# A change to a kernel

A Trainium2 kernel in raw Bass. Each change is traced through the code before it is run; then its result is given, and at the end why.

## The inputs

The reference program's inputs, by name, type and shape:

~~~text
x: float32 [3125, 64]
src: int32 [100000]
dst: int32 [100000]
edge_weight: float32 [100000]
L1_gnn_W_self: float32 [64, 64]
L1_gnn_b_self: float32 [64]
L1_gnn_W_neigh: float32 [64, 64]
L1_gnn_b_neigh: float32 [64]
L2_gnn_Wxz: float32 [3, 64, 64]
L2_gnn_bxz: float32 [64]
L2_gnn_Whz: float32 [3, 64, 64]
L2_gnn_bhz: float32 [64]
L2_gnn_Wxr: float32 [3, 64, 64]
L2_gnn_bxr: float32 [64]
L2_gnn_Whr: float32 [3, 64, 64]
L2_gnn_bhr: float32 [64]
L2_gnn_Wxh: float32 [3, 64, 64]
L2_gnn_bxh: float32 [64]
L2_gnn_Whh: float32 [3, 64, 64]
L2_gnn_bhh: float32 [64]
L3_gnn_qTrans: float32 [64, 64]
L3_gnn_kTrans: float32 [64, 64]
L3_gnn_vTrans: float32 [64, 64]
~~~

## The kernel

This version passes the check below. Parts that the changes do not touch are left out, as marked.

~~~python
from contextlib import ExitStack
import concourse.bass as bass
from concourse import mybir
P = 128
N = 3125
D = 64
E = 100000
HEADS = 4
HD = D // HEADS
T = -(-N // P)
NR = T * P
LAST = N - (T - 1) * P
G = 10
GE = G * P
NG = -(-E // GE)
ECP = NG * G
FULL = E // GE
REST = (E - FULL * GE) // G
CELLS = NR * NR
TILE_CELLS = NR * P
LANDED = 16 * G
ZEROED_AHEAD = 4
LOAD_EVERY = 2
LOADS_FROM = T - ZEROED_AHEAD
assert NG % 2 and LOADS_FROM + LOAD_EVERY * (T - 1) <= NG
PAD = NR - 1
BANK = 512
CHUNKS = [(c, min(BANK, NR - c)) for c in range(0, NR, BANK)]
PAIRS = T // 2
NPROP = 6
KEPT = 5
STREAMED = T - KEPT
# ... lines 33 to 35 left out
RING = 5
VW = 32
# ... lines 38 to 47 left out
def gnn_layers(nc, x, src, dst, edge_weight, W_self, b_self, W_neigh, b_neigh,
               Wxz, bxz, bhz, Wxh, bxh, bhh, qTrans, kTrans, vTrans, out):
    with ExitStack() as ctx:
        def sb(name, shape, dt, c=ctx):
            return c.enter_context(nc.sbuf_tensor(name, shape, dt))
        table = nc.dram_tensor("table", [CELLS + GE, 2], F32, kind="Internal").ap()
        keys_dram = nc.dram_tensor("keys_dram", [NG, P * G], F32, kind="Internal").ap()
        weights_dram = nc.dram_tensor("weights_dram", [NR, NR], F32, kind="Internal").ap()
# ... lines 56 to 61 stand in the diff
            "deg_out": sb("deg_out", [P, T], F32),
            "w_self": sb("w_self", [D + 1, D], F32),
# ... lines 64 to 70 left out
        with ExitStack() as c:
            build_matrices(nc, c, k, sb, table, keys_dram, weights_dram, counts_dram, x, src, dst, edge_weight,
                           W_self, b_self, W_neigh, b_neigh, Wxz, bxz, bhz, Wxh, bxh, bhh, qTrans, kTrans, vTrans)
        with ExitStack() as c:
            propagating_layers(nc, c, k, sb, weights_dram, counts_dram)
        with ExitStack() as c:
            attention_layer(nc, c, k, sb, counts_dram, out)
def build_matrices(nc, c, k, sb, table, keys_dram, weights_dram, counts_dram, x, src, dst, edge_weight,
                   W_self, b_self, W_neigh, b_neigh, Wxz, bxz, bhz, Wxh, bxh, bhh, qTrans, kTrans, vTrans):
    def sem(name):
        return c.enter_context(nc.semaphore(name))
    ZEROS = 2 * NR // 4
    src_i, dst_i = sb("src_i", [P, ECP], I32, c), sb("dst_i", [P, ECP], I32, c)
    w_e = sb("w_e", [P, ECP], F32, c)
    partition = sb("partition", [P, G], F32, c)
    keys = sb("keys", [P, ECP], F32, c)
# ... lines 87 to 93 stand in the diff
    zero_bf = sb("zero_bf", [1, P], BF16, c)
    ones_f = sb("ones_f", [P, P], F32, c)
# ... lines 96 to 102 left out
    schedule = sb("schedule", [1, 2, T], F32, c)
    load_at = sb("load_at", [1, T + 1], F32, c)
# ... lines 105 to 111 stand in the diff
    is_row, is_tile = sb("is_row", [P, 2, G, P], BF16, c), sb("is_tile", [P, 2, G, T], BF16, c)
    first_rel = sb("first_rel", [P, 2, G], F32, c)
    cell = sb("cell", [P, 2, G], U32, c)
    amount = sb("amount", [P, 2, G, 2], F32, c)
    cells = sb("cells", [P, T, P, 2], F32, c)
    w_tile, c_tile = sb("w_tile", [P, 2, T, P], F32, c), sb("c_tile", [P, 2, T, P], F32, c)
    deg_parts = sb("deg_parts", [P, T, T], F32, c)
    neigh_in = sb("neigh_in", [D, 2, D], F32, c)
    self_in = sb("self_in", [D, D], F32, c)
    bias_in = sb("bias_in", [D + 1, 3 * D], F32, c)
# ... lines 122 to 129 stand in the diff
    dve_step, pool_step, turned_copied = sem("dve_step"), sem("pool_step"), sem("turned_copied")
    keys_ready, keys_stored = sem("keys_ready"), sem("keys_stored")
    extremes_ready, extremes_turned = sem("extremes_ready"), sem("extremes_turned")
    needs_ready, group_started = sem("needs_ready"), sem("group_started")
    row_landed = [sem(f"row_landed{b}") for b in range(2)]
    compared, equal_ready = sem("compared"), sem("equal_ready")
    totals_ready, cells_ready = sem("totals_ready"), sem("cells_ready")
    scattered, group_taken = sem("scattered"), sem("group_taken")
# ... lines 138 to 156 stand in the diff
                     (self_in[:], W_self), (neigh_in[:, 0], W_neigh), (neigh_in[:, 1], W_neigh),
                     (k["qk"][:, 0:D], qTrans), (k["qk"][:, D:2 * D], kTrans), (k["v"][:], vTrans)]
            for g, w in enumerate((Wxz, Wxh)):
                cols = slice(g * D, (g + 1) * D)
                small += [(k["cheb0"][0:D, cols], w[0]), (cheb2_in[:, cols], w[2])]
                for half in range(2):
                    rows = slice(half * D, (half + 1) * D)
                    small += [(k["cheb1"][rows, cols], w[1]), (k["cheb2"][rows, cols], w[2])]
            for to, frm in small:
                sp.dma_start(to, frm).then_inc(small_landed, 16)
            row = slice(D, D + 1)
            for to, frm in ((k["w_self"][row, :], b_self), (bias_in[row, 0:D], b_neigh),
                            (k["cheb0"][row, 0:D], bxz), (bias_in[row, D:2 * D], bhz),
                            (k["cheb0"][row, D:2 * D], bxh), (bias_in[row, 2 * D:3 * D], bhh)):
                sp.dma_start(to, frm.rearrange("(a f) -> a f", a=1)).then_inc(small_landed, 16)
            sp.wait_ge(keys_ready, 1)
            sp.dma_start(keys_dram.rearrange("g (p j) -> p g j", j=G),
                         keys[:].rearrange("p (g j) -> p g j", j=G)).then_inc(keys_stored, 16)
            sp.wait_ge(keys_stored, 16)
            def load_row(g, b):
                sp.dma_start(key_row[:, b, :], keys_dram[bass.ds(g, 1), :].to_broadcast([P, GE])
                             ).then_inc(row_landed[b], 16)
            for b in range(2):
                load_row(b, b)
            with sp.Fori(1, NG // 2) as i:
                for b in range(2):
                    sp.wait_ge(compared, 2 * i - 1 + b)
                    load_row(2 * i + b, b)
            sp.wait_ge(compared, NG - 2)
            load_row(NG - 1, 0)
# ... lines 187 to 192 stand in the diff
            def zero_tile(t):
                for quarter in range(4):
                    cols = slice(quarter * ZEROS, (quarter + 1) * ZEROS)
                    act.dma_start(blocks[bass.ds(t, 1), :, cols].rearrange("a p c -> (a p) c"), zeros[:]
                                  ).then_inc(quarter_zeroed, 16)
                act.wait_ge(quarter_zeroed, 64 * t + 64)
                act.sem_inc(tiles_zeroed, 1)
            for t in range(2):
                zero_tile(t)
            act.wait_ge(turned_ready, 1)
            nc.scalar.copy(k["w_neigh"][:], turned[:, 0, 0:D]).then_inc(turned_copied, 1)
            nc.scalar.copy(k["w_self"][0:D, :], turned[0:D, 0, D:2 * D]).then_inc(turned_copied, 1)
            act.wait_ge(needs_ready, 4)
            for t in range(2, ZEROED_AHEAD):
                zero_tile(t)
            with act.Fori(ZEROED_AHEAD, T) as t:
                start = act.value_load(zero_need[0:1, bass.ds(t, 1)], min_val=1, max_val=T)
                act.wait_ge(group_started, start)
                zero_tile(t)
            whole = table[0:CELLS].rearrange("(d s p c) two -> d p s (c two)", d=T, p=P, c=P)
            for b in range(2):
                act.sem_inc(stored[b], 32)
            def load(t):
                need = act.value_load(load_need[0:1, bass.ds(t, 1)], min_val=LANDED, max_val=LANDED * NG)
                act.wait_ge(scattered, need)
                act.dma_start(cells[:].rearrange("p s c two -> p s (c two)"),
                              whole[bass.ds(t, 1)].rearrange("a p s c -> (a p) s c")).then_inc(cells_landed, 16)
            def split(t, b, n):
                act.wait_ge(cells_landed, 16 * t + 16)
                act.wait_ge(stored[b], 32 * n + 32)
                for s in range(T):
                    ins = nc.scalar.activation(w_tile[:, b, s], cells[:, s, :, 0], ACT.Copy,
                                               accum_out=deg_parts[:, s, bass.ds(t, 1)])
                ins.then_inc(w_split, 1)
                nc.scalar.copy(c_tile[:, b], cells[:, :, :, 1]).then_inc(c_split, 1)
            def store(t, b):
                start = act.value_load(store_need[0:1, bass.ds(t, 1)], min_val=LANDED, max_val=LANDED * NG)
                act.wait_ge(scattered, start)
# ... lines 231 to 250 stand in the diff
            steps = [0]
            def link(ins):
                steps[0] += 1
                ins.then_inc(dve_step, 1)
                dve.wait_ge(dve_step, steps[0])
            nc.vector.memset(src_i[:], PAD).then_inc(edges_cleared, 1)
            nc.vector.memset(dst_i[:], PAD).then_inc(edges_cleared, 1)
            nc.vector.memset(w_e[:], 0.0).then_inc(edges_cleared, 1)
            nc.vector.memset(zeros[:], 0.0).then_inc(zeros_ready, 1)
            nc.vector.memset(k["x"][:, T - 1, :], 0.0).then_inc(small_cleared, 1)
            nc.vector.memset(ones_bf[:], 1.0).then_inc(small_cleared, 1)
# ... lines 262 to 269 stand in the diff
                                           ).then_inc(keys_ready, 1)
            dve.wait_ge(keys_ready, 1)
            link(nc.vector.tensor_scalar(dst_i[:], dst_i[:], P - 1, None, ALU.bitwise_and))
# ... lines 273 to 278 stand in the diff
            link(nc.vector.tensor_tensor(w_e[:], w_e[:], parts[:, :, 1], ALU.subtract))
            link(nc.vector.tensor_copy(parts[:, :, 2], w_e[:]))
# ... lines 281 to 287 stand in the diff
            dve.wait_ge(pool_step, 8)
            nc.vector.tensor_scalar(uses[:, 1], tiles_iota[0:NG, :], group_extremes[:, 0:1], group_less[0:NG, :],
# ... lines 290 to 293 left out
            nc.vector.tensor_scalar(zeroed_need[:], turned[0:1, 1, 0:NG], 1.0, None, ALU.add).then_inc(needs_ready, 1)
# ... lines 295 to 297 left out
            link(nc.vector.tensor_scalar(schedule[:, 0], tiles_iota[0:1, :], float(LOAD_EVERY * LANDED),
                                         float(LOADS_FROM * LANDED), ALU.mult, ALU.add))
            link(nc.vector.tensor_scalar(schedule[:, 1], tiles_iota[0:1, :], float(1 - ZEROED_AHEAD), None, ALU.add))
            link(nc.vector.memset(load_at[:, T:T + 1], float(NG * LANDED)))
# ... lines 302 to 307 stand in the diff
                                           ALU.add, ALU.min).then_inc(needs_ready, 1)
            def compare(g, b, landed):
                dve.wait_ge(row_landed[b], landed)
                for j in range(G):
                    ins = nc.vector.tensor_scalar(equal[b][:, j * GE:(j + 1) * GE], key_row[:, b, :],
                                                  keys[:, bass.ds(g * G + j, 1)], None, ALU.is_equal)
                ins.then_inc(compared, 1)
                edges = bass.ds(g * G, G)
                nc.vector.tensor_copy(parts_g[:, b], parts[:, edges, :])
                nc.vector.tensor_tensor(keys_rel[:, b], keys[:, edges], dummy[:], ALU.subtract)
                nc.vector.tensor_tensor(is_row[:, b], rows_iota[:].unsqueeze(1).to_broadcast([P, G, P]),
                                        dst_i[:, edges].unsqueeze(2).to_broadcast([P, G, P]), ALU.is_equal)
# ... lines 320 to 322 left out
                diagonal = equal[b][:].rearrange("p (j r) -> p j r", j=G)[:, :, 0:GE:G]
# ... lines 324 to 326 left out
            def choose_cells(g, b):
                dve.wait_ge(totals_ready, g + 1)
                sums = totals[:, b, 0:8 * G].rearrange("p (j c) -> p j c", c=8)
                nc.vector.scalar_tensor_tensor(first_rel[:, b], sums[:, :, 4], 0.0, keys_rel[:, b],
                                               ALU.is_equal, ALU.mult).then_inc(firsts_ready, 1)
                dve.wait_ge(firsts_ready, g + 1)
                nc.vector.tensor_reduce(amount[:, b, :, 0], sums[:, :, 0:3], AX.X, ALU.add)
                nc.vector.tensor_copy(amount[:, b, :, 1], sums[:, :, 3]).then_inc(totals_free, 1)
                nc.vector.tensor_tensor(cell[:, b], first_rel[:, b], dummy[:], ALU.add).then_inc(cells_ready, 1)
# ... lines 336 to 339 left out
            with dve.Fori(1, NG // 2) as i:
# ... lines 341 to 350 left out
            row = slice(D, D + 1)
            link(nc.vector.tensor_tensor(k["cheb0"][0:D, :], k["cheb0"][0:D, :], cheb2_in[:], ALU.subtract))
            link(nc.vector.tensor_scalar(k["cheb2"][:], k["cheb2"][:], 2.0, None, ALU.mult))
# ... lines 354 to 360 stand in the diff
            pe.wait_ge(small_landed, 16 * SMALL)
# ... lines 362 to 369 left out
            for n in range(2):
                ins = nc.tensor.transpose(turned[0:T, 1, (n + 1) * P:(n + 1) * P + NG], uses[:, n],
                                          k["ident"][0:NG, 0:NG])
            ins.then_inc(extremes_turned, 1)
            pe.wait_ge(extremes_ready, 3)
            pe.wait_ge(needs_ready, 1)
            for n in range(2):
                ins = nc.tensor.matmul(turned[0:1, 1, n * P:n * P + T], tile_uses[:, n:n + 1], k["ident"][0:T, 0:T],
                                       start=True, stop=True, skip_group_check=True)
            ins.then_inc(extremes_turned, 1)
            nc.tensor.matmul(degrees[:, 0:T], zero_bf[:], zero_bf[:, 0:T], start=True, stop=False, skip_group_check=True)
            def add_up(g, b):
                pe.wait_ge(totals_free, g + 1)
                pe.wait_ge(equal_ready, g + 1)
                by_column = equal[b][:, 0:G * GE].rearrange("p (j q m) -> p j m q", j=G, m=G)
# ... lines 385 to 395 stand in the diff
                ins.then_inc(totals_ready, 1)
            with pe.Fori(0, NG // 2) as i:
# ... lines 398 to 401 left out
        def _(pool):
# ... lines 403 to 416 left out
            nc.gpsimd.iota(landed_count[:], pattern=[[1, 1]], base=LANDED, channel_multiplier=LANDED,
# ... lines 418 to 426 left out
            pool.wait_ge(needs_ready, 4)
            pool.wait_ge(dummies_zeroed, 16)
            def scatter(g, b):
# ... lines 430 to 433 left out
                for j in range(G):
                    nc.gpsimd.indirect_dma_start(
                        out=table, out_offset=bass.IndirectOffsetOnAxis(ap=cell[:, b, j:j + 1], axis=0),
                        in_=amount[:, b, j, :], in_offset=None, compute_op=ALU.add).then_inc(scattered, 16)
# ... lines 438 to 440 left out
            pool.wait_ge(scattered, LANDED)
            scatter(1, 1)
            with pool.Fori(1, NG // 2) as i:
                for b in range(2):
                    pool.wait_ge(cells_ready, 2 * i + b + 1)
                    pool.wait_ge(scattered, (2 * i + b) * LANDED)
                    scatter(2 * i + b, b)
            pool.wait_ge(cells_ready, NG)
            pool.wait_ge(scattered, (NG - 1) * LANDED)
            scatter(NG - 1, 0)
            pool.wait_ge(scattered, LANDED * NG)
def layer_norm(nc, dve, link, x, h, centred, stat, var_ready, std_ready, layer):
    whole = [P, T, D]
    link(nc.vector.tensor_reduce(stat[:, 0], x[:], AX.X, ALU.add))
    link(nc.vector.tensor_scalar(stat[:, 0], stat[:, 0], 1.0 / D, None, ALU.mult))
    link(nc.vector.tensor_tensor(centred[:], x[:], stat[:, 0].unsqueeze(2).to_broadcast(whole), ALU.subtract))
    link(nc.vector.tensor_tensor(h[:], centred[:], centred[:], ALU.mult))
    link(nc.vector.tensor_reduce(stat[:, 1], h[:], AX.X, ALU.add))
    nc.vector.tensor_scalar(stat[:, 1], stat[:, 1], 1.0 / D, EPS, ALU.mult, ALU.add).then_inc(var_ready, 1)
    dve.wait_ge(std_ready, layer + 1)
    link(nc.vector.reciprocal(stat[:, 0], stat[:, 2]))
    link(nc.vector.tensor_tensor(centred[:], centred[:], stat[:, 0].unsqueeze(2).to_broadcast(whole), ALU.mult))
    link(nc.vector.tensor_scalar(h[:], centred[:], 0.0, None, ALU.max))
def propagating_layers(nc, c, k, sb, weights_dram, counts_dram):
# ... lines 465 to 472 stand in the diff
    y_t = sb("y_t", [P, 2, NR], F32, c)
    tiles = sb("tiles", [P, 2, 2, NR], F32, c)
    resident = sb("resident", [P, KEPT, NR], F32, c)
# ... lines 476 to 479 left out
    banks = c.enter_context(nc.psum_tensor("banks", [P, 8, BANK], F32))
# ... lines 481 to 483 left out
    order = {name: n for n, name in enumerate(stages)}
    banks_filled, banks_read = sem("banks_filled"), sem("banks_read")
    consts_set, dve_step = sem("consts_set"), sem("dve_step_c")
    var_ready, std_ready = sem("var_ready"), sem("std_ready")
# ... lines 488 to 494 left out
    resident_landed, resident_used = sem("resident_landed"), sem("resident_used")
    USES = STREAMED // 4
    with nc.Block() as block:
        @block.sync
# ... lines 499 to 515 stand in the diff
                act.wait_ge(var_ready, layer + 1)
                nc.scalar.activation(stat[:, 2], stat[:, 1], ACT.Sqrt).then_inc(std_ready, 1)
            def copy_banks(stage, to, rows):
                act.wait_ge(banks_filled, order[stage] + 1)
                for n, (c0, w) in enumerate(CHUNKS):
                    ins = nc.scalar.copy(to[rows, c0:c0 + w], banks[rows, n, 0:w])
                ins.then_inc(banks_read, 1)
            def feed(prop):
                act.wait_ge(xs_ready, prop + 1)
                with act.Fori(0, USES) as i:
                    for b in range(2):
                        act.wait_ge(slot_free[b][1], USES * prop + i + 1)
                        nc.scalar.copy(xs_pair[:, b], xs[:, bass.ds(4 * i + 2 * b, 2), :]).then_inc(pair_ready[b], 1)
# ... lines 529 to 541 stand in the diff
            act.wait_ge(gate_ready, 1)
            nc.scalar.activation(tmp[:], gate[:, :, 0:D], ACT.Sigmoid, scale=-1.0).then_inc(gate_done, 1)
            nc.scalar.activation(h[:], gate[:, :, D:2 * D], ACT.Tanh).then_inc(gate_done, 1)
        @block.vector
        def _(dve):
            steps = [0]
            def link(ins):
                steps[0] += 1
                ins.then_inc(dve_step, 1)
                dve.wait_ge(dve_step, steps[0])
            def nodes_of(stage, width=D, bank=0):
                dve.wait_ge(banks_filled, order[stage] + 1)
                return flat[:, bank * BANK:bank * BANK + T * width].rearrange("p (t f) -> p t f", f=width)
# ... lines 555 to 561 stand in the diff
            link(nc.vector.tensor_tensor(clipped[:, 1], clipped[:, 1], scale[:, INV], ALU.max))
            nc.vector.tensor_scalar(clipped[:, 0], k["deg_in"][:], 1.0, None, ALU.max).then_inc(deg_ready, 1)
# ... lines 564 to 567 left out
            link(nc.vector.tensor_tensor(scale[:, DIS], scale[:, DIS], scale[:, ROOT], ALU.mult))
            link(nc.vector.tensor_scalar(scale[:, NDIS], scale[:, DIS], -1.0, None, ALU.mult))
# ... lines 570 to 577 stand in the diff
                    nc.vector.tensor_tensor(xs[:], y, per_node(TWICE), ALU.mult).then_inc(xs_ready, 1)
                nc.vector.tensor_tensor(tmp[:], y, per_node(DINV), ALU.mult).then_inc(banks_read, 1)
# ... lines 580 to 586 stand in the diff
            link(nc.vector.tensor_tensor(x[:], own, x[:], ALU.add))
# ... lines 588 to 594 stand in the diff
            nc.vector.tensor_tensor(xs[:], y, per_node(TWICE), ALU.mult).then_inc(banks_read, 1)
            dve.wait_ge(banks_read, order["nodes4"] + 1)
# ... lines 597 to 601 left out
            nc.vector.tensor_tensor(gate[:], gate[:], own, ALU.add).then_inc(gate_ready, 1)
            dve.wait_ge(gate_done, 2)
            link(nc.vector.tensor_tensor(acc[:], tmp[:], h[:], ALU.mult))
            link(nc.vector.tensor_tensor(x[:], x[:], acc[:], ALU.add))
        @block.tensor
        def _(pe):
# ... lines 608 to 610 left out
            def product(prop, turn=None):
                begin(f"sums{prop}")
                for n, (c0, w) in enumerate(CHUNKS):
                    nc.tensor.matmul(banks[:, n, 0:w], zero_row[:, 0:P], zero_row[:, 0:w], start=True, stop=False,
                                     skip_group_check=True)
                def add(half, n, c0, w, features, tile):
                    return nc.tensor.matmul(banks[half * D:half * D + D, n, 0:w], features, tile[:, c0:c0 + w],
                                            start=False, stop=True, skip_group_check=True)
                def streamed(i):
                    for b in range(2):
                        pe.wait_ge(pair_ready[b], USES * prop + i + 1)
                        for f in range(2):
                            pe.wait_ge(tiles_landed[b][f], 16 * USES * prop + 16 * i + 16)
                            for n in range(ENDS[f], ENDS[f + 1]):
                                for half in range(2):
                                    ins = add(half, n, *CHUNKS[n], xs_pair[:, b, half], tiles[:, b, half])
                            ins.then_inc(slot_free[b][f], 1)
                for t in range(0, KEPT, 2):
                    streamed(t // 2)
                    if t == 0:
                        pe.wait_ge(resident_landed, 16 * (prop // 3 + 1))
                    for n, (c0, w) in enumerate(CHUNKS):
                        for half in range(min(2, KEPT - t)):
                            ins = add(half, n, c0, w, xs[:, STREAMED + t + half], resident[:, t + half])
                ins.then_inc(resident_used, 1)
                with pe.Fori(-(-KEPT // 2), USES) as i:
                    streamed(i)
                pe.wait_ge(slot_free[1][1], USES * prop + USES + 1)
                nc.tensor.matmul(banks[0:1, 7, 0:1], zero_row[:, 0:1], zero_row[:, 0:1], start=True, stop=True,
                                 skip_group_check=True).then_inc(banks_filled, 1)
            def by_nodes(stage, terms, width, bank=0, last=True):
                for t in range(T):
                    to = flat[:, bank * BANK + t * width:bank * BANK + (t + 1) * width]
                    for n, (lhs, rhs) in enumerate(terms):
                        ins = nc.tensor.matmul(to, lhs[:, t * P:(t + 1) * P], rhs, start=(n == 0),
                                               stop=(n == len(terms) - 1), skip_group_check=True)
                if last:
                    ins.then_inc(banks_filled, 1)
            def turn(layer, ready):
                begin(f"turn{layer}")
                pe.wait_ge(xs_ready, ready)
                for t in range(T):
                    ins = nc.tensor.transpose(flat[0:D, t * P:(t + 1) * P], h[:, t, :], k["ident"][:])
                ins.then_inc(banks_filled, 1)
# ... lines 655 to 661 stand in the diff
                by_nodes(f"nodes{prop}", [(y_t[:, 0], k["fold"][:])], D)
            turn(1, 4)
            product(3)
            begin("linear3")
            by_nodes("linear3", [(h_t, k["w_self"][:])], D, last=False)
# ... lines 667 to 675 left out
            by_nodes("gate_self", [(h_t, k["cheb0"][:])], 2 * D)
def attention_layer(nc, c, k, sb, counts_dram, out):
    def sem(name):
# ... lines 679 to 686 stand in the diff
    q6, k6 = sb("q6", [NPART * HD, HEADS, NR], BF16, c), sb("k6", [NPART * HD, HEADS, NR], BF16, c)
    v_all = sb("v_all", [P, T, HEADS, VW], F32, c)
# ... lines 689 to 695 left out
    banks = c.enter_context(nc.psum_tensor("banks_d", [P, 8, BANK], F32))
# ... lines 697 to 699 left out
    dve_step, consts_set = sem("dve_step_d"), sem("consts_set_d")
    var_ready, std_ready = sem("var_ready_d"), sem("std_ready_d")
# ... lines 702 to 713 left out
    USES = T // RING
    def over_tiles(eng, c_reg, body):
        with eng.Fori(0, T // RING) as i:
            for j in range(RING):
                body(RING * i + j, j, c_reg * USES + i, c_reg * T + RING * i + j)
    def over_chunks(eng, chunk):
        with eng.Fori(0, SC) as ci:
            chunk(ci, 4)
        chunk(SC, T - 4 * SC)
    low, high = slice(0, 2), slice(2, 4)
    LOOPED = (T - 2) // RING * RING
    with nc.Block() as block:
        @block.sync
        def _(sp):
            for n in range(3):
                sp.wait_ge(parts_ready, n + 1)
                sp.dma_start(parts_dram[n].rearrange("w h d n -> (w h d) n"), part[:, n]).then_inc(parts_stored, 16)
            sp.wait_ge(parts_stored, 48)
            for n in range(NPART):
                rows = slice(n * HD, (n + 1) * HD)
                sp.dma_start(q6[rows], parts_dram[QPART[n], 0].rearrange("h d n -> d h n")).then_inc(rows_placed, 16)
                sp.dma_start(k6[rows], parts_dram[KPART[n], 1].rearrange("h d n -> d h n")).then_inc(rows_placed, 16)
            blocks = counts_dram.rearrange("(s p) d -> p s d", p=P)
            def chunk(ci, width):
                def load(t, j, n, u):
                    sp.wait_ge(counts_turned, u + 1)
                    sp.dma_start(count[:, j, 0:width], blocks[:, bass.ds(4 * ci, width), bass.ds(t * P, P)]
                                 ).then_inc(count_landed[j], 16)
                over_tiles(sp, ci, load)
            over_chunks(sp, chunk)
            sp.wait_ge(out_ready, 1)
            sp.dma_start(out[0:(T - 1) * P].rearrange("(t p) f -> p t f", p=P), tmp[:, 0:T - 1]).then_inc(out_stored, 16)
            sp.dma_start(out[(T - 1) * P:N], tmp[0:LAST, T - 1]).then_inc(out_stored, 16)
            sp.wait_ge(out_stored, 32)
        @block.scalar
        def _(act):
            act.wait_ge(var_ready, 1)
            nc.scalar.activation(stat[:, 2], stat[:, 1], ACT.Sqrt).then_inc(std_ready, 1)
            act.wait_ge(turned, 1)
            for n, (c0, w) in enumerate(CHUNKS):
                nc.scalar.copy(h_t[:, c0:c0 + w], banks[0:D, n, 0:w]).then_inc(h_t_ready, 1)
            for n, (c0, w) in enumerate(CHUNKS):
                act.wait_ge(qk_ready, n + 1)
                ins = nc.scalar.copy(qk_t[:, c0:c0 + w], banks[:, n, 0:w])
            ins.then_inc(qk_copied, 1)
            act.wait_ge(consts_set, 2)
            nc.scalar.activation(stat[:, 0, 0:1], shift[:, 1:2], ACT.Exp)
            for f in range(2):
                act.sem_inc(scores_read[f], 1)
            def chunk(ci, width):
                W = width * P
# ... lines 765 to 777 left out
        def _(dve):
            steps = [0]
            def link(ins):
                steps[0] += 1
                ins.then_inc(dve_step, 1)
                dve.wait_ge(dve_step, steps[0])
            layer_norm(nc, dve, link, x, h, tmp, stat, var_ready, std_ready, 0)
            dve.sem_inc(h_ready, 1)
            nc.vector.memset(zero_row[:], 0.0).then_inc(consts_set, 1)
            nc.vector.memset(shift[:, 0:1], CLIP)
            nc.vector.memset(shift[:, 1:2], -CLIP).then_inc(consts_set, 1)
# ... lines 789 to 801 left out
            def weigher(ci, width):
                W = width * P
# ... lines 804 to 815 left out
                def turn(i, first):
                    for j in range(first, RING):
                        weigh(RING * i + j, j, ci * USES + i, ci * T + RING * i + j)
# ... lines 819 to 821 left out
                def first():
                    weigh(0, 0, ci * USES, ci * T)
                def others():
                    turn(0, 1)
                    with dve.Fori(1, USES) as i:
# ... lines 827 to 835 left out
            with dve.Fori(0, SC - 1) as ci:
# ... lines 837 to 841 left out
            link(nc.vector.tensor_scalar(den[:], o[:, :, :, HD], 1e-8, None, ALU.add))
            link(nc.vector.reciprocal(den[:], den[:]))
            link(nc.vector.tensor_tensor(tmp[:].rearrange("p t (h f) -> p (t h) f", h=HEADS),
# ... lines 845 to 847 left out
            nc.vector.tensor_tensor(tmp[:], tmp[:], x[:], ALU.add).then_inc(out_ready, 1)
        @block.tensor
        def _(pe):
            pe.wait_ge(h_ready, 1)
            for t in range(T):
                ins = nc.tensor.transpose(flat[0:D, t * P:(t + 1) * P], h[:, t, :], k["ident"][:])
            ins.then_inc(turned, 1)
            for n, (c0, w) in enumerate(CHUNKS):
                pe.wait_ge(h_t_ready, n + 1)
                nc.tensor.matmul(banks[:, n, 0:w], k["qk"][:], h_t[:, c0:c0 + w], start=True, stop=True
                                 ).then_inc(qk_ready, 1)
            pe.wait_ge(qk_copied, 1)
            for t in range(T):
                ins = nc.tensor.matmul(flat[:, t * D:(t + 1) * D], h_t[:, t * P:(t + 1) * P], k["v"][:], start=True,
                                       stop=True, skip_group_check=True)
            ins.then_inc(v_made, 1)
            pe.wait_ge(v_copied, 1)
            pe.wait_ge(consts_set, 2)
# ... lines 866 to 868 left out
            def steps(ci, width):
                W = width * P
                def score(t, j, n, u):
                    for hd in range(HEADS):
# ... lines 873 to 875 left out
                        ins = nc.tensor.matmul(scores[:, hd, 0:W], k6[:, hd, bass.ds(t * P, P)],
                                               q6[:, hd, bass.ds(ci * BANK, W)], start=True, stop=True)
                        if hd % 2:
                            ins.then_inc(scored[f], 1)
                    pe.wait_ge(count_landed[j], 16 * n + 16)
                    pe.wait_ge(weighted, u + 1)
                    for s in range(width):
                        ins = nc.tensor.transpose(count_t[j % 3][:, s * P:(s + 1) * P], count[:, j, s, :], k["ident"][:])
                    ins.then_inc(counts_turned, 1)
                def add_values(j, u):
                    pe.wait_ge(weighted, u + 3)
                    for hd in range(HEADS):
                        ins = nc.tensor.matmul(acc[hd * VW:(hd + 1) * VW, 0:W], v_tile[:, j, hd * VW:(hd + 1) * VW],
                                               att[:, j, hd, 0:W], start=False, stop=True, skip_group_check=True)
                    ins.then_inc(values_added, 1)
                def step(t, j, n):
                    score(t, j, ci * USES + n, ci * T + t)
                    add_values((j - 2) % RING, ci * T + t - 2)
                def scores_of(t):
                    score(t, t, ci * USES, ci * T + t)
                def tiles():
                    pe.wait_ge(acc_read, ci + 1)
                    nc.tensor.matmul(acc[:, 0:W], zero_row[:, 0:P], zero_row[:, 0:W], start=True, stop=False,
                                     skip_group_check=True)
# ... lines 900 to 923 left out
            for t in range(T):
                ins = nc.tensor.transpose(flat[:, t * P:(t + 1) * P], o_t[:, t * P:(t + 1) * P], k["ident"][:])
            ins.then_inc(nodes_ready, 1)
# ... lines 927 to 944 left out
~~~

## The check

Each version is built for the chip and then run in the instruction-level simulator with its race detector on. The run must end, and the outputs must be finite and agree with the reference within bounds. A version can fail by a data race, a semaphore race, a deadlock, NaN or inf, wrong values, a read of memory that it has not written, or a refusal by the build. The simulator fills memory that was never written with NaN and refuses most reads of bytes that still belong to an earlier tile.

## Change 1, to the kernel above

~~~diff
--- before.py
+++ after.py
@@ -56,6 +56,8 @@
         counts_dram = nc.dram_tensor("counts_dram", [NR, NR], F32, kind="Internal").ap()
         k = {
             "x": sb("x_nodes", [P, T, D], F32),
+            "h": sb("h", [P, T, D], F32),
+            "stat": sb("stat", [P, 3, T], F32),
             "ident": sb("ident", [P, P], F32),
             "fold": sb("fold", [P, D], F32),
             "deg_in": sb("deg_in", [P, T], F32),
@@ -87,7 +89,7 @@
     keys_rel = sb("keys_rel", [P, 2, G], F32, c)
     dst_tile = sb("dst_tile", [P, ECP], I32, c)
     dummy = sb("dummy_cell", [P, G], F32, c)
-    parts = sb("parts", [P, ECP, 10], BF16, c)
+    parts = sb("parts", [P, ECP, 5], BF16, c)
     zeros = sb("zeros", [P, ZEROS], F32, c)
     earlier = sb("earlier", [P, P], BF16, c)
     ones_bf = sb("ones_bf", [P, P], BF16, c)
@@ -105,7 +107,7 @@
     zeroed_need = sb("zeroed_need", [1, NG], I32, c)
     zero_need, load_need = sb("zero_need", [1, T], I32, c), sb("load_need", [1, T], I32, c)
     store_need = sb("store_need", [1, T], I32, c)
-    parts_g = sb("parts_g", [P, 2, G, 10], BF16, c)
+    parts_g = sb("parts_g", [P, 2, G, 5], BF16, c)
     key_row = sb("key_row", [P, 2, GE], F32, c)
     equal = [sb(f"equal{b}", [P, G * (GE + 1)], BF16, c) for b in range(2)]
     equal_earlier = sb("equal_earlier", [P, 2, G, P], BF16, c)
@@ -122,8 +124,10 @@
     cheb2_in = sb("cheb2_in", [D, 2 * D], F32, c)
     totals = c.enter_context(nc.psum_tensor("totals", [P, 2, BANK], F32))
     turned = c.enter_context(nc.psum_tensor("turned", [P, 2, BANK], F32))
+    centred = key_row[:].rearrange("p b r -> p (b r)")[:, 0:T * D].rearrange("p (t f) -> p t f", f=D)
     degrees = c.enter_context(nc.psum_tensor("degrees", [P, BANK], F32))
     edges_cleared, edges_landed = sem("edges_cleared"), sem("edges_landed")
+    weights_landed = sem("weights_landed")
     zeros_ready, dummies_zeroed, tiles_zeroed = sem("zeros_ready"), sem("dummies_zeroed"), sem("tiles_zeroed")
     quarter_zeroed = sem("quarter_zeroed")
     small_cleared, small_landed = sem("small_cleared"), sem("small_landed")
@@ -138,19 +142,20 @@
     turned_ready = sem("turned_ready")
     firsts_ready, totals_free = sem("firsts_ready"), sem("totals_free")
     cells_landed, w_split, c_split = sem("cells_landed"), sem("w_split"), sem("c_split")
+    var_ready, std_ready = sem("var_ready_a"), sem("std_ready_a")
     stored = [sem(f"tiles_stored{b}") for b in range(2)]
-    def edge_dmas(sp, tile, dram):
+    def edge_dmas(sp, tile, dram, landed):
         sp.dma_start(tile[:, 0:FULL * G].rearrange("p (g j) -> p g j", j=G),
-                     dram[0:FULL * GE].rearrange("(g p j) -> p g j", p=P, j=G)).then_inc(edges_landed, 16)
+                     dram[0:FULL * GE].rearrange("(g p j) -> p g j", p=P, j=G)).then_inc(landed, 16)
         sp.dma_start(tile[0:REST, FULL * G:ECP],
-                     dram[FULL * GE:E].rearrange("(p j) -> p j", j=G)).then_inc(edges_landed, 16)
+                     dram[FULL * GE:E].rearrange("(p j) -> p j", j=G)).then_inc(landed, 16)
     with nc.Block() as block:
         @block.sync
         def _(sp):
             sp.wait_ge(edges_cleared, 3)
-            edge_dmas(sp, src_i, src)
-            edge_dmas(sp, dst_i, dst)
-            edge_dmas(sp, w_e, edge_weight)
+            edge_dmas(sp, src_i, src, edges_landed)
+            edge_dmas(sp, dst_i, dst, edges_landed)
+            edge_dmas(sp, w_e, edge_weight, weights_landed)
             sp.wait_ge(small_cleared, 3)
             small = [(k["x"][:, 0:T - 1, :], x[0:(T - 1) * P].rearrange("(t p) f -> p t f", p=P)),
                      (k["x"][0:LAST, T - 1, :], x[(T - 1) * P:N]),
@@ -187,6 +192,7 @@
         @block.scalar
         def _(act):
             act.wait_ge(zeros_ready, 1)
+            act.wait_ge(row_landed[1], 16)
             blocks = table[0:CELLS].rearrange("(t p c) two -> t p (c two)", p=P, c=NR)
             act.dma_start(table[CELLS:CELLS + GE].rearrange("(p j) two -> p (j two)", p=P),
                           zeros[:, 0:2 * G]).then_inc(dummies_zeroed, 16)
@@ -231,20 +237,44 @@
                 for matrix, tile in ((weights_dram, w_tile), (counts_dram, c_tile)):
                     act.dma_start(matrix.rearrange("(s p) d -> p s d", p=P)[:, :, bass.ds(t * P, P)], tile[:, b]
                                   ).then_inc(stored[b], 16)
+            def split_done(t):
+                act.wait_ge(w_split, t + 1)
+                act.wait_ge(c_split, t + 1)
             load(0)
             split(0, 0, 0)
-            with act.Fori(0, PAIRS) as i:
+            with act.Fori(0, PAIRS - 1) as i:
                 for b in range(2):
                     t = 2 * i + b
-                    act.wait_ge(w_split, t + 1)
-                    act.wait_ge(c_split, t + 1)
+                    split_done(t)
                     load(t + 1)
                     store(t, b)
                     split(t + 1, 1 - b, i + b)
-            act.wait_ge(w_split, T)
-            act.wait_ge(c_split, T)
-            store(T - 1, 0)
-            act.wait_ge(stored[0], 32 * (PAIRS + 2))
+            split_done(T - 3)
+            load(T - 2)
+            store(T - 3, 0)
+            split(T - 2, 1, PAIRS - 1)
+            split_done(T - 2)
+            store(T - 2, 1)
+            act.wait_ge(scattered, LANDED * NG)
+            halves = (slice(0, PAIRS), slice(PAIRS, T))
+            for half in halves:
+                act.dma_start(cells[:, half].rearrange("p s c two -> p s (c two)"),
+                              whole[T - 1, :, half]).then_inc(cells_landed, 16)
+            act.wait_ge(stored[0], 32 * PAIRS + 32)
+            for f, half in enumerate(halves):
+                act.wait_ge(cells_landed, 16 * (T + f))
+                for s in range(half.start, half.stop):
+                    ins = nc.scalar.activation(w_tile[:, 0, s], cells[:, s, :, 0], ACT.Copy,
+                                               accum_out=deg_parts[:, s, T - 1:T])
+                ins.then_inc(w_split, 1)
+                nc.scalar.copy(c_tile[:, 0, half], cells[:, half, :, 1]).then_inc(c_split, 1)
+                split_done(T - 1 + f)
+                for matrix, tile in ((weights_dram, w_tile), (counts_dram, c_tile)):
+                    act.dma_start(matrix.rearrange("(s p) d -> p s d", p=P)[:, half, (T - 1) * P:T * P], tile[:, 0, half]
+                                  ).then_inc(stored[0], 16)
+            act.wait_ge(var_ready, 1)
+            nc.scalar.activation(k["stat"][:, 2], k["stat"][:, 1], ACT.Sqrt).then_inc(std_ready, 1)
+            act.wait_ge(stored[0], 32 * (PAIRS + 3))
             act.wait_ge(stored[1], 32 * (PAIRS + 1))
         @block.vector
         def _(dve):
@@ -262,8 +292,7 @@
             nc.vector.memset(zero_bf[:], 0.0).then_inc(small_cleared, 1)
             link(nc.vector.memset(ones_f[:], 1.0))
             link(nc.vector.memset(parts[:, :, 4:5], 1.0))
-            link(nc.vector.memset(parts[:, :, 9:10], 0.0))
-            dve.wait_ge(edges_landed, 16 * 6)
+            dve.wait_ge(edges_landed, 16 * 4)
             link(nc.vector.tensor_scalar(dst_tile[:], dst_i[:], P.bit_length() - 1, None, ALU.logical_shift_right))
             link(nc.vector.scalar_tensor_tensor(keys[:], src_i[:], float(P), dst_i[:], ALU.mult, ALU.add))
             nc.vector.scalar_tensor_tensor(keys[:], dst_tile[:], float(TILE_CELLS - P), keys[:], ALU.mult, ALU.add
@@ -273,6 +302,7 @@
             of_groups = dst_tile[:].rearrange("p (g j) -> p g j", j=G)
             nc.vector.tensor_reduce(extremes[:, 0], of_groups, AX.X, ALU.max)
             nc.vector.tensor_reduce(extremes[:, 1], of_groups, AX.X, ALU.min).then_inc(extremes_ready, 1)
+            dve.wait_ge(weights_landed, 16 * 2)
             link(nc.vector.tensor_copy(parts[:, :, 0], w_e[:]))
             link(nc.vector.tensor_tensor(w_e[:], w_e[:], parts[:, :, 0], ALU.subtract))
             link(nc.vector.tensor_copy(parts[:, :, 1], w_e[:]))
@@ -281,7 +311,6 @@
             dve.wait_ge(pool_step, 2)
             link(nc.vector.memset(parts[:, 0:FULL * G, 3:4], 1.0))
             link(nc.vector.tensor_scalar(parts[:, FULL * G:ECP, 3], partition[:], float(REST), None, ALU.is_lt))
-            link(nc.vector.tensor_copy(parts[:, :, 5:9], parts[:, :, 0:4]))
             dve.wait_ge(extremes_turned, 1)
             nc.vector.tensor_reduce(group_extremes[:, 0:1], turned[0:NG, 1, 0:P], AX.X, ALU.max)
             link(nc.vector.tensor_reduce(group_extremes[:, 1:2], turned[0:NG, 1, P:2 * P], AX.X, ALU.min))
@@ -302,6 +331,8 @@
             dve.wait_ge(extremes_turned, 3)
             link(nc.vector.tensor_tensor(load_at[:, 0:T], turned[0:1, 1, 0:T], schedule[:, 0], ALU.max))
             nc.vector.tensor_copy(load_need[:], load_at[:, 0:T]).then_inc(needs_ready, 1)
+            dve.wait_ge(needs_ready, 2)
+            link(nc.vector.tensor_scalar(load_at[:, T - 1:T], load_at[:, T - 1:T], float(-2 * LANDED), None, ALU.add))
             nc.vector.tensor_scalar(store_need[:], load_at[:, 1:T + 1], float(LANDED), float(NG * LANDED),
                                     ALU.add, ALU.min).then_inc(needs_ready, 1)
             nc.vector.scalar_tensor_tensor(zero_need[:], turned[0:1, 1, P:P + T], float(NG + 1), schedule[:, 1],
@@ -354,7 +385,8 @@
             link(nc.vector.tensor_tensor(k["w_self"][row, :], k["w_self"][row, :], bias_in[row, 0:D], ALU.add))
             link(nc.vector.tensor_tensor(k["cheb0"][row, :], k["cheb0"][row, :], bias_in[row, D:3 * D], ALU.add))
             link(nc.vector.tensor_copy(k["deg_in"][:], degrees[:, 0:T]))
-            dve.wait_ge(w_split, T)
+            layer_norm(nc, dve, link, k["x"], k["h"], centred, k["stat"], var_ready, std_ready, 0)
+            dve.wait_ge(w_split, T + 1)
             link(nc.vector.tensor_reduce(k["deg_out"][:], deg_parts[:], AX.X, ALU.add))
         @block.tensor
         def _(pe):
@@ -385,11 +417,11 @@
                 for m in range(G):
                     sums = totals[:, b, 8 * m:8 * m + 5]
                     for j in range(G):
-                        flagged = 0 if j < m else 5
-                        nc.tensor.matmul(sums, by_column[:, j, m, :], parts_g[:, b, j, flagged:flagged + 5],
-                                         start=(j == 0), stop=False, skip_group_check=True)
+                        cols = 5 if j < m else 4
+                        nc.tensor.matmul(sums[:, 0:cols], by_column[:, j, m, :], parts_g[:, b, j, 0:cols],
+                                         start=(j == 0), stop=(j == G - 1), skip_group_check=True)
                     nc.tensor.matmul(sums[:, 4:5], equal_earlier[:, b, m, :], ones_bf[:, 0:1],
-                                     start=False, stop=True, skip_group_check=True)
+                                     start=(m == 0), stop=True, skip_group_check=True)
                 for j in range(G):
                     ins = nc.tensor.matmul(degrees[:, 0:T], is_row[:, b, j, :], is_tile[:, b, j, :], start=False,
                                            stop=True, skip_group_check=True)
@@ -465,8 +497,8 @@
     def sem(name):
         return c.enter_context(nc.semaphore(name))
     x = k["x"]
-    h, xs, tmp = sb("h", [P, T, D], F32, c), sb("xs", [P, T, D], F32, c), sb("tmp", [P, T, D], F32, c)
-    stat = sb("stat", [P, 3, T], F32, c)
+    h, stat = k["h"], k["stat"]
+    xs, tmp = sb("xs", [P, T, D], F32, c), sb("tmp", [P, T, D], F32, c)
     acc = sb("acc", [P, T, D], F32, c)
     gate = sb("gate", [P, T, 2 * D], F32, c)
     h_t = sb("h_t", [D + 1, NR], F32, c)
@@ -499,17 +531,20 @@
         def _(sp):
             for prop in range(NPROP):
                 matrix = (counts_dram if prop < 3 else weights_dram).rearrange("(t p) d -> p t d", p=P)
-                if prop in (0, 3):
-                    if prop:
-                        sp.wait_ge(resident_used, prop)
-                    sp.dma_start(resident[:], matrix[:, STREAMED:T, :]).then_inc(resident_landed, 16)
-                with sp.Fori(0, USES) as i:
+                def stream(i):
                     for b in range(2):
                         for f in range(2):
                             cols = slice(CHUNKS[ENDS[f]][0], sum(CHUNKS[ENDS[f + 1] - 1]))
                             sp.wait_ge(slot_free[b][f], USES * prop + i + 1)
                             sp.dma_start(tiles[:, b, :, cols], matrix[:, bass.ds(4 * i + 2 * b, 2), cols]
                                          ).then_inc(tiles_landed[b][f], 16)
+                stream(0)
+                if prop in (0, 3):
+                    if prop:
+                        sp.wait_ge(resident_used, prop)
+                    sp.dma_start(resident[:], matrix[:, STREAMED:T, :]).then_inc(resident_landed, 16)
+                with sp.Fori(1, USES) as i:
+                    stream(i)
         @block.scalar
         def _(act):
             def root(layer):
@@ -529,13 +564,12 @@
                 copy_banks(f"sums{prop}", y_t[:, 1 if prop == 5 else 0], slice(0, P))
             act.wait_ge(deg_ready, 1)
             nc.scalar.activation(scale[:, DINV:DIS + 1], clipped[:], ACT.Sqrt).then_inc(root_ready, 1)
-            root(0)
             for prop in range(3):
                 feed(prop)
-            root(1)
+            root(0)
             copy_banks("turn1", h_t, slice(0, D))
             feed(3)
-            root(2)
+            root(1)
             copy_banks("turn2", h_t, slice(0, D))
             feed(4)
             feed(5)
@@ -555,7 +589,6 @@
             def per_node(n, width=D):
                 return scale[:, n].unsqueeze(2).to_broadcast([P, T, width])
             nc.vector.memset(zero_row[:], 0.0).then_inc(consts_set, 1)
-            nc.vector.memset(h_t[D:D + 1, :], 1.0).then_inc(consts_set, 1)
             link(nc.vector.tensor_scalar(scale[:, ROOT], k["deg_out"][:], 0.0, None, ALU.is_gt))
             link(nc.vector.tensor_tensor(clipped[:, 1], k["deg_out"][:], scale[:, ROOT], ALU.mult))
             link(nc.vector.tensor_scalar(scale[:, INV], scale[:, ROOT], -1.0, 1.0, ALU.mult, ALU.add))
@@ -570,8 +603,8 @@
             link(nc.vector.tensor_scalar(scale[:, ROOT], k["deg_in"][:], 0.0, None, ALU.is_gt))
             link(nc.vector.tensor_tensor(scale[:, DINV], scale[:, DINV], scale[:, ROOT], ALU.mult))
             link(nc.vector.tensor_tensor(scale[:, TWICE], scale[:, DINV], scale[:, DINV], ALU.mult))
-            layer_norm(nc, dve, link, x, h, tmp, stat, var_ready, std_ready, 0)
             nc.vector.tensor_tensor(xs[:], h[:], per_node(DINV), ALU.mult).then_inc(xs_ready, 1)
+            link(nc.vector.memset(h_t[D:D + 1, :], 1.0))
             for prop in range(3):
                 y = nodes_of(f"nodes{prop}")
                 if prop < 2:
@@ -580,7 +613,7 @@
                 dve.wait_ge(banks_read, order[f"nodes{prop}"] + 1)
                 link(nc.vector.tensor_tensor(acc[:], acc[:] if prop else h[:], tmp[:], ALU.add))
             link(nc.vector.scalar_tensor_tensor(x[:], acc[:], 0.25, x[:], ALU.mult, ALU.add))
-            layer_norm(nc, dve, link, x, h, tmp, stat, var_ready, std_ready, 1)
+            layer_norm(nc, dve, link, x, h, tmp, stat, var_ready, std_ready, 0)
             nc.vector.tensor_copy(xs[:], h[:]).then_inc(xs_ready, 1)
             own = nodes_of("linear3", bank=0)
             near = nodes_of("linear3", bank=4)
@@ -588,7 +621,7 @@
             nc.vector.tensor_tensor(tmp[:], near, per_node(INV), ALU.mult).then_inc(banks_read, 1)
             dve.wait_ge(banks_read, order["linear3"] + 1)
             link(nc.vector.tensor_tensor(x[:], x[:], tmp[:], ALU.add))
-            layer_norm(nc, dve, link, x, h, tmp, stat, var_ready, std_ready, 2)
+            layer_norm(nc, dve, link, x, h, tmp, stat, var_ready, std_ready, 1)
             nc.vector.tensor_tensor(xs[:], h[:], per_node(DIS), ALU.mult).then_inc(xs_ready, 1)
             link(nc.vector.tensor_tensor(scale[:, TWICE], scale[:, DIS], scale[:, NDIS], ALU.mult))
             y = nodes_of("nodes4")
@@ -655,7 +688,7 @@
             for b in range(2):
                 for f in range(2):
                     pe.sem_inc(slot_free[b][f], 1)
-            pe.wait_ge(consts_set, 2)
+            pe.wait_ge(consts_set, 1)
             for prop in range(3):
                 product(prop)
                 begin(f"nodes{prop}")
@@ -679,8 +712,7 @@
         return c.enter_context(nc.semaphore(name))
     parts_dram = nc.dram_tensor("parts_dram", [3, 2, HEADS, HD, NR], BF16, kind="Internal").ap()
     x = k["x"]
-    h, tmp = sb("h_d", [P, T, D], F32, c), sb("tmp_d", [P, T, D], F32, c)
-    stat = sb("stat_d", [P, 3, T], F32, c)
+    h, stat, tmp = k["h"], k["stat"], sb("tmp_d", [P, T, D], F32, c)
     h_t = sb("h_t_d", [D, NR], F32, c)
     qk_t = sb("qk_t", [P, NR], F32, c)
     part = sb("qk_part", [P, 3, NR], BF16, c)
~~~

### Trace

1. Hunks in diff order.
 - `k` gains `h` and `stat`.
 - `parts` and `parts_g` go from 10 columns to 5.
 - `centred` becomes a view of `key_row`. New semaphores are `weights_landed`, `var_ready_a` and `std_ready_a`.
 - `edge_dmas` takes its semaphore as an argument.
 - ScalarE first waits on `row_landed[1]`.
 - The ScalarE load/split/store loop is shortened, and the last tile is done in two halves on `cells_landed`, `w_split`, `c_split` and `stored[0]`. A Sqrt is added.
 - VectorE drops the copy to columns 5:9, lowers `load_at[T-1]`, runs a layer norm, and waits for `w_split` at T + 1.
 - `add_up` uses 4 or 5 columns.
 - In the propagating layers `h` and `stat` are shared, `stream(0)` precedes the resident load, the first layer norm is gone, and the `h_t` ones row moves.
 - In the attention layer `h` and `stat` are shared.

2. Constants: T = 25, NR = 3200, GE = 1280, NG = 79, ECP = 790, LANDED = 160, PAIRS = 12, LOADS_FROM = 21. Space: `k` grows by 6400 + 300 bytes per partition, while `parts` and `parts_g` shrink by 7900 + 200 in the build phase. The other phases only move the same tensors, so space does not grow.

3. Edge semaphores. src and dst give four DMAs, 64, and VectorE waits for `16 * 4`. The weights give 32, and `dve.wait_ge(weights_landed, 16 * 2)` stands before the first read of `w_e`. Both are full counts. Keys need only src and dst. Any reader in the left-out lines is unseen.

4. Can `act.wait_ge(row_landed[1], 16)` deadlock? `load_row(1, 1)` needs `keys_stored`, `keys_ready`, `edges_landed` and `small_cleared`, all from sync and VectorE. None of the printed ones needs ScalarE. The second load into slot 1 waits for `compared`, which follows a wait on the first landing, so the increments are ordered. No cycle.

5. Does `add_up` keep the sums? For m = 0 all ten matmuls write columns 0:4, the first with `start`. Column 4 is then written by the `equal_earlier` matmul with `start=True`. Per the Trainium skill's PSUM page that clears the bits of the whole bank but not the data, and columns 0:4 of m = 0 are complete. For m = 1, j = 0 starts on five columns, j = 1 to 9 add on four, and the last adds to column 4, whose bit is set. For m = 9, j = 0 to 8 use five. The old columns 5:9 repeated 0:4 and column 9 was zero, so the values are equal.

6. Is `centred` free? It covers 1600 of the 2560 floats of `key_row`. Loads into it end with `load_row(NG - 1, 0)`, and each load is waited for by a `compare` on VectorE itself. The layer norm comes after the loop, on the same queue. `k["x"]` comes through `small_landed`; VectorE's wait for it would be in lines 341 to 350, left out, but the cheb lines before the layer norm already read such data.

7. Layer norm handshake: VectorE increments `var_ready`, ScalarE runs Sqrt after the last stores, then VectorE waits for `std_ready` 1. ScalarE's earlier waits (`scattered` 79 * 160, `cells_landed`, `stored`) need pool and DMAs only, with the group work already past on VectorE. No cycle is visible.

8. `load_at[T-1]` is lowered by 320 after `needs_ready` reaches 2, so after `load_need` was copied. `store_need[23]` becomes at least 69 * 160 - 320 + 160, or 68 * 160, within the `value_load` bounds. A store depends on its split, not on this number, which only paces it.

9. The shortened loop, i = 0 to 10. First trip: t = 0, load(1), store(0, 0), split(1, 1, 0), then t = 1. Last: t = 21, load(22), store(21, 1), split(22, 0, 11), which waits for `stored[0]` 384 = 32 + 11 * 32. After it load(23), store(22, 0), and split(23, 1, 11) waits for `stored[1]` 384, met likewise. `cells_landed` then stands at 16 * 24 = 384. `store(23, 1)` follows.

10. Last tile. Two DMAs are issued back to back:
 `act.dma_start(cells[:, half]..., whole[T - 1, :, half]).then_inc(cells_landed, 16)`
 with no wait between them. They write `cells[:, 0:12]` and `cells[:, 12:25]`, and both increment `cells_landed`, from 384 up to 416. The wait before `stored[0]` (32 * 13 = 416, all twelve stores) says nothing of these loads.

11. Then, for f = 0, `act.wait_ge(cells_landed, 16 * (T + f))` waits for 400. What makes 400? Sixteen increments from either DMA, or a mix. The question is whether the first DMA must finish first. Both are on the ScalarE queue, but the Trainium skill's DMA page says that completion is not FIFO per issuing engine. Its section on the increment of 16 says that with two DMAs in flight on one semaphore, an intermediate wait can pass on the later one's increments while the earlier still lacks data. The activations for s = 0 to 11 then read `cells[:, 0:12]` that may hold tile 23's cells or half of each.

12. Is there another order that closes it? ScalarE waits on nothing else tied to the first half: `scattered` comes before the issue, and `stored[0]` counts other DMAs. The f = 1 wait for 416 is a full count and safe, but it follows the f = 0 reads. Elsewhere in the printed code DMAs in flight together have separate semaphores (`row_landed[b]`, `tiles_landed[b][f]`, `count_landed[j]`) or one full-count wait (`quarter_zeroed`, 64; `parts_stored`, 48). So this wait can be met by different increments: a semaphore race, and under it unordered reads of `cells`.

13. Remaining counts: `w_split` gets 24 + 2 = T + 1, matching VectorE's wait. `split_done(T - 1 + f)` waits for 25, then 26. `stored[0]` ends at 416 + 64 = 480 = 32 * 15, and `stored[1]` at 32 + 12 * 32 = 416. All agree.

14. Propagating layers: `stream(0)` waits for `slot_free` at USES * prop + 1, which does not depend on the resident load, and PE asks for `resident_landed` after `streamed(0)`. So the swap is safe. The ones row of `h_t` is linked before the fourth `xs_ready`, and `turn(1, 4)` waits for that, so `linear3` sees it. `consts_set` now has one printed increment, with PE waiting for 1. Layers 0 and 1 match `root(0)` and `root(1)`. `h` is complete from the build block.

15. Weighing: every other place closes, except that left-out lines stay unseen. The `cells_landed` wait at 400 is open on the code's own structure. The race detector should name the shared semaphore first; a report of a data race on `cells` is the second possibility. A pass would need the simulator to treat one queue's DMAs as finishing in order. Forecast: a semaphore race.

Verdict before the run: it fails with a semaphore race (chance of passing: 17 in 100).

### Result

The version failed with a semaphore race.

~~~text
SemaphoreRace: Activation (I-770) waits for semaphore $129 cells_landed >= 400, which can be met by Activation (I-766) (incremented it to 400) and also by Activation (I-767) (incremented it to 416): on hardware the wait may pass after either.
~~~

## Trying a fix

Step 11 found this fault: the f = 0 wait for `cells_landed` at 400 is the one named. I-766, which reaches 400, is the first half's DMA, and I-767, which reaches 416, the second's. Each half needs a count of its own.

~~~diff
--- before.py
+++ after.py
@@ -145,4 +145,5 @@
     var_ready, std_ready = sem("var_ready_a"), sem("std_ready_a")
     stored = [sem(f"tiles_stored{b}") for b in range(2)]
+    half_landed = [sem(f"half_landed{f}") for f in range(2)]
     def edge_dmas(sp, tile, dram, landed):
         sp.dma_start(tile[:, 0:FULL * G].rearrange("p (g j) -> p g j", j=G),
@@ -258,10 +259,10 @@
             act.wait_ge(scattered, LANDED * NG)
             halves = (slice(0, PAIRS), slice(PAIRS, T))
-            for half in halves:
+            for f, half in enumerate(halves):
                 act.dma_start(cells[:, half].rearrange("p s c two -> p s (c two)"),
-                              whole[T - 1, :, half]).then_inc(cells_landed, 16)
+                              whole[T - 1, :, half]).then_inc(half_landed[f], 16)
             act.wait_ge(stored[0], 32 * PAIRS + 32)
             for f, half in enumerate(halves):
-                act.wait_ge(cells_landed, 16 * (T + f))
+                act.wait_ge(half_landed[f], 16)
                 for s in range(half.start, half.stop):
                     ins = nc.scalar.activation(w_tile[:, 0, s], cells[:, s, :, 0], ACT.Copy,
~~~

Each new semaphore receives one DMA's 16, so a wait for 16 can be met only by its own half. `cells_landed` ends at 384, which the wait of `split(23, 1, 11)` counts in full, and both loads stay in flight. Two more semaphores are taken. The four last stores share `stored[0]`, but its only later wait is for the full 480. A fault hidden behind the first, likely in left-out lines, is the main risk. Chance of passing: 86 in 100.

The patched version passed the check.

The run confirms that a count per half closes the race, and no second fault shows; the patched version was not run on a chip. The patch cures the fault and adds no more order than needed: both loads stay in flight, and each wait covers its own half. It gives up two semaphores and no part of the change. The four last stores on `stored[0]` need no mending, since the wait after them is for their full count.

## Why change 1 failed

The deciding rule is in the Trainium skill's DMA page: completion is not FIFO per issuing engine, and two DMAs in flight on one semaphore can satisfy a wait before the first has fully landed. Before the change, one load was in flight at a time, because `load(t + 1)` followed the waits on `w_split` and `c_split`. A chip would be harmed by the page's account: activations could read stale `cells[:, 0:12]`.

The trace in hindsight. Steps 10 and 11 decided it, and both hold. Step 12 rightly found no other wait tied to the first half.

Step 15's second possibility, a data race on `cells`, is the consequence of the same shared semaphore; the patched version does not have it, since each half's readers wait on that half's own count. The patch leaves the other places that the trace closed as they were, so the pass agrees with steps 5, 6, 8, 13 and 14, though no run tested any of them alone. Step 6 rested on left-out lines for the wait on `small_landed`.

To carry over. When a change splits one DMA into several in flight together, check that each partial wait has its own semaphore, or that a shared one is waited for only at the full count of all of them. An issue order on one queue does not make the first increments belong to the first DMA.
